# A change to a kernel

A Trainium2 kernel in raw Bass. Each change is traced through the code before it is run; then its result is given, and at the end why.

## The inputs

The reference program's inputs, by name, type and shape:

~~~text
x: float32 [4, 512, 512]
ctx_512: float32 [4, 512, 128]
mask_SxS2_bk1: bool [512, 512]
mask_BxS2_bf0: bool [4, 512]
L0_xattn_Wq: float32 [128, 128]
L0_xattn_bq: float32 [128]
L0_xattn_Wk: float32 [128, 128]
L0_xattn_bk: float32 [128]
L0_ffn_router_w: float32 [512, 8]
L0_ffn_gate_up_w: float32 [8, 512, 512]
L0_ffn_down_w: float32 [8, 256, 512]
L0_ffn_shared_gate_w: float32 [512, 256]
L0_ffn_shared_up_w: float32 [512, 256]
L0_ffn_shared_down_w: float32 [256, 512]
~~~

## The kernel

This version passes the check below. Parts that the changes do not touch are left out, as marked.

~~~python
import numpy as np
import concourse.bass as bass
from concourse import mybir
from contextlib import ExitStack
P = 128
B, S, D, H = 4, 512, 512, 128
T = B * S
TILES = T // P
RT = S // P
KC = D // P
E, K, I = 8, 2, 256
IC = I // P
SHARED = 0
CH = 2
ROUTED = (K * T + E * (P - 1)) // P
JOBS = TILES + ROUTED
EPS = 1e-5
SCALING = float(H) ** -0.5
BIG = 3e38
MASKED = -1e30
SCRATCH = 2048
XS = 4
X2S = 6
TS = 3
LAG = 2
AHEAD = 2
ROW = D + E
CHUNKS = 3 * (E + 1)
EARLY = 3 * (E - 1)
NC = K * TILES
BOUNDS = (0, 2, 3, 5, 7, 9, 11, 13, 14, 15, 16, 17, 18, 19, 20, 21, 21)
BIAS = 8
CAREFUL = 8
READY = EARLY + 1
LAST = CHUNKS - 3
PARTS = ((0, 8), (8, 16), (16, 24), (24, 28), (28, NC))
FIRST = TILES - LAG
def build(nc, x, ctx, mask, kpad, wq, bq, wk, bk, router_w, gate_up_w, down_w, sg_w, su_w, sd_w, out):
    f32r = mybir.dt.float32r
    f32, bf16, f16, i32, u8 = mybir.dt.float32, mybir.dt.bfloat16, mybir.dt.float16, mybir.dt.int32, mybir.dt.uint8
    ALU, ACT, X = mybir.AluOpType, mybir.ActivationFunctionType, mybir.AxisListType.X
    x_t = x.rearrange("b (r p) d -> (b r) p d", p=P)
    out_t = out.rearrange("(t p) d -> t p d", p=P)
    xn_dram = nc.dram_tensor("xn_rows", (T, ROW), f32, kind="Internal").ap()
    xn_t = xn_dram.rearrange("(t p) d -> t p d", p=P)
    stack = ExitStack()
    with stack:
        def sem(name):
            return stack.enter_context(nc.semaphore(name))
        def sems(name, n=XS):
            return [sem(f"{name}{i}") for i in range(n)]
        top_of = [(nc.sbuf_base + 31) // 32 * 32]
        size = {f32: 4, f32r: 4, bf16: 2, f16: 2, i32: 4, u8: 1}
        def at(offset, name, shape, dt=f32):
            return nc.alloc_sbuf_tensor_at(name, shape, dt, offset=offset, align_bytes=32)
        def new(name, shape, dt=f32):
            offset = top_of[0]
            top_of[0] = (offset + int(np.prod(shape[1:])) * size[dt] + 31) // 32 * 32
            assert top_of[0] <= nc.sbuf_usable_end
            return at(offset, name, shape, dt)
        def here():
            return top_of[0]
        gu_hi_at = here()
        gu_hi = new("gu_hi", [P, E + 1, KC, 2 * I], f32r)
        dn_hi_at = here()
        dn_hi = new("dn_hi", [P, E + 1, IC, D], f32r)
        gu_lo_at = here()
        gu_lo = new("gu_lo", [P, E + 1, KC, 2 * I], bf16)
        dn_lo_at = here()
        dn_lo = new("dn_lo", [P, E + 1, IC, D], bf16)
        ctx_in = at(gu_hi_at + 6 * 8192, "ctx_in", [P, TILES, H])
        qkT = at(gu_hi_at + 7 * 8192, "qkT", [P, 2 * T])
        ctxT = at(dn_hi_at + 6 * 4096, "ctxT", [P, 2, S])
        mask_pen = at(dn_hi_at + 7 * 4096, "mask_pen", [P, RT, S], bf16)
        kpad_pen = at(dn_hi_at + 8 * 4096, "kpad_pen", [P, B, S], bf16)
        mask_in = at(gu_lo_at + 6 * 4096, "mask_in", [P, RT, S], u8)
        kpad_in = at(gu_lo_at + 6 * 4096 + 2048, "kpad_in", [P, B, S], u8)
        xn = at(gu_lo_at + 7 * 4096, "xn", [P, XS, D])
        wqk = at(dn_lo_at + 6 * 2048, "wqk", [P, 2, H])
        wqkT = at(dn_lo_at + 6 * 2048 + 1024, "wqkT", [P, 2, H])
        pen = at(dn_lo_at + 7 * 2048, "pen", [P, XS, S], bf16)
        pen1 = at(gu_lo_at + 6 * 4096, "pen1", [P, RT, S], bf16)
        x_hi_at = here()
        x_hi = new("x_hi", [P, TS, KC, P], f32r)
        x_lo_at = here()
        x_lo = new("x_lo", [P, TS, KC, P], f32r)
        x_bf_at = here()
        x_bf = new("x_bf", [P, TS, KC, P], bf16)
        h = new("h", [P, 2, I])
        h_hi = new("h_hi", [P, 2, IC, P], f32r)
        h_lo = new("h_lo", [P, 2, IC, P], f32r)
        h_bf = new("h_bf", [P, 2, IC, P], bf16)
        stage = new("stage", [P, 3, CH, D])
        x2_at = here()
        x2 = new("x2", [P, X2S, D])
        xin_at = here()
        xin = new("xin", [P, XS, D])
        new("xg_end", [P, XS * E])
        y = at(x2_at, "y", [P, XS, D])
        xg = at(xin_at, "xg", [P, XS, ROW])
        arena = [x2_at + XS * D * 4]
        def old(name, shape, dt=f32):
            offset = arena[0]
            arena[0] = (offset + int(np.prod(shape[1:])) * size[dt] + 31) // 32 * 32
            assert arena[0] <= xin_at + XS * D * 4
            return at(offset, name, shape, dt)
        oh = old("oh", [P, K, TILES * E])
        eq_at = arena[0]
        eq = old("eq", [P, TILES, E])
        lgs = old("lgs", [P, TILES, E])
        both = at(eq_at, "both", [P, K, TILES * E])
        both2_at = arena[0]
        both2 = old("both2", [P, K, TILES * E])
        hole = at(both2_at, "hole", [P, ROUTED])
        as_large = at(both2_at, "as_large", [P, 2, E, E])
        place = old("place", [P, TILES, E])
        other = at(arena[0], "other", [P, XS - 1, ROUTED])
        larger = at(arena[0], "larger", [P, 2, E, E])
        cmp = old("cmp", [P, E, TILES])
        ecmp = at(x2_at + XS * D * 4, "ecmp", [P, ROUTED, E], bf16)
        G = old("G", [P, ROUTED, NC], f16)
        R = old("R", [P, ROUTED, NC], f16)
        OB = [at(gu_hi_at + 8 * 8192 + 2 * P * first, f"OB{first}", [P, P, end - first], f16) for first, end in PARTS]
        rows_wide = at(x_hi_at + 2048, "rows_wide", [P, P, NC // 4], f16)
        jobs_wide = at(dn_hi_at + 8 * 4096, "jobs_wide", [P, ROUTED, NC], f16)
        ident = new("ident", [P, P])
        ones = new("ones", [P, P], bf16)
# ... lines 128 to 139 left out
        efl = new("efl", [P, ROUTED])
        ohs = at(x_bf_at + 1024, "ohs", [P, (TILES + 2) * E], bf16)
        p8 = at(x_bf_at + 1024 + 288, "p8", [P, TILES, E])
        top = new("top", [P, K, TILES])
        best = new("best", [P, TILES])
# ... lines 145 to 171 left out
        spent = new("spent", [P, 1])
        zeros = at(x2_at + (X2S - 1) * D * 4, "zeros", [P, D])
        qT = qkT[:, 0:T]
        kT = qkT[:, T:2 * T]
        bank = [stack.enter_context(nc.psum_tensor(f"bank{i}", [P, 512], f32)) for i in range(8)]
# ... lines 177 to 184 left out
        def ps_g(n):
            return bank[0] if n >= TILES - 1 and n % 2 else bank[4]
        def ps_y(n):
            return bank[1] if n >= FIRST - 1 and n % 2 else bank[6]
        def pen_of(t):
            return pen1[:, t % RT, :] if t // RT == 1 else pen[:, t % XS, :]
        def ps_hT(n):
            return bank[7] if n == TILES - 1 else bank[5]
        def rows_T(n):
            src = ps_xT[n % 2 if n >= TILES else 0]
            return src[:].rearrange("p (k t) -> p k t", k=KC)
        ld_w, ld_b, ld_ctx0, ld_ctx1, ld_ctx, ld_mask, ld_rw = (
            sem("ld_w"), sem("ld_b"), sem("ld_ctx0"), sem("ld_ctx1"), sem("ld_ctx"), sem("ld_mask"), sem("ld_rw"))
        ld_x, ld_st, st_xn, st_y = sems("ld_x"), sems("ld_st", 3), sems("st_xn"), sems("st_y", X2S)
        gt_xg, add_y = sems("gt_xg"), sems("add_y")
        st_trash, st_p8 = sem("st_trash"), sem("st_p8")
        c_ident, c_half, c_table, zero_s = sem("c_ident"), sem("c_half"), sem("c_table"), sem("zero_s")
        hi_s, lo_s, lolast_s, rwhi_s, rwlo_s = sem("hi_s"), sem("lo_s"), sem("lolast_s"), sem("rwhi_s"), sem("rwlo_s")
        bq_ready, wT_ps, wT_ready, ctxT_ps, ctxT_ready, proj_ps, proj_ready = (
            sem("bq_ready"), sem("wT_ps"), sem("wT_ready"), sem("ctxT_ps"), sem("ctxT_ready"), sem("proj_ps"),
            sem("proj_ready"))
        pen_ready, pens_s, pen_s = sem("pen_ready"), sem("pens_s"), sem("pen_s")
        score_ps, raw_s, max_s, nbias_s, exp_s, rinv_s, x2_s = (
            sem("score_ps"), sem("raw_s"), sem("max_s"), sem("nbias_s"), sem("exp_s"), sem("rinv_s"), sem("x2_s"))
        bn1_s, bn2_s, mv1_s, mv2_s, ve_s, rstd_s, nrstd_s, nmr_s, xn_s = (
            sem("bn1_s"), sem("bn2_s"), sem("mv1_s"), sem("mv2_s"), sem("ve_s"), sem("rstd_s"), sem("nrstd_s"), sem("nmr_s"), sem("xn_s"))
        xT_ps, xhi_s, xbf_s, xlo_s, logit_ps = (
            sem("xT_ps"), sem("xhi_s"), sem("xbf_s"), sem("xlo_s"), sem("logit_ps"))
        g_ps, act_s, sm_s, h_s, hT_ps, hhi_s, hbf_s, hlo_s, y_ps, y_s = (
            sem("g_ps"), sem("act_s"), sem("sm_s"), sem("h_s"), sem("hT_ps"), sem("hhi_s"), sem("hbf_s"), sem("hlo_s"),
            sem("y_ps"), sem("y_s"))
        lgs_s, pexp_s, p8_s, oh_s, ohs_s, rank_ps, G_s, R_s, OB_s, map_ps, wide_s, expert_s, row_s, table_s, scatter_s, need_s = (
            sem("lgs_s"), sem("pexp_s"), sem("p8_s"), sem("oh_s"), sem("ohs_s"), sem("rank_ps"), sem("G_s"), sem("R_s"),
            sem("OB_s"), sem("map_ps"), sem("wide_s"), sem("expert_s"), sem("row_s"), sem("table_s"), sem("scatter_s"), sem("need_s"))
        pool_step, dve_step, ylast_s = sem("pool_step"), sem("dve_step"), sem("ylast_s")
        block = stack.enter_context(nc.Block())
        gu_src = gate_up_w.rearrange("e (k p) f -> e p k f", p=P)
        dn_src = down_w.rearrange("e (k p) d -> e p k d", p=P)
        def third(pair, c):
            place, i = c // 3, c % 3
            return pair[0][:, place, CH * i:CH * (i + 1), :] if i < 2 else pair[1][:, place]
        def chunks(s):
            return range(BOUNDS[s], BOUNDS[s + 1])
        def stored_xn(t):
            return 16 * (t // XS + 1)
        def stored_y(t):
            return 16 * (t // X2S + 1)
        @block.sync
        def _(sp):
            ctx_rows = ctx.rearrange("b (r p) h -> p (b r) h", p=P)
            sp.dma_start(wqk[:, 0, :], wq).then_inc(ld_w, 16)
            sp.dma_start(wqk[:, 1, :], wk).then_inc(ld_w, 16)
            sp.dma_start(ctx_in[:, 0:RT], ctx_rows[:, 0:RT]).then_inc(ld_ctx0, 16)
            for t in range(AHEAD):
                sp.dma_start(xin[:, t, :], x_t[t]).then_inc(ld_x[t], 16)
            for i in range(2):
                for half, w in enumerate((sg_w, su_w)):
                    sp.dma_start(stage[:, i, :, half * I:(half + 1) * I],
                                 w.rearrange("(k p) f -> p k f", p=P)[:, CH * i:CH * (i + 1), :]).then_inc(ld_st[i], 16)
            sp.dma_start(ctx_in[:, RT:2 * RT], ctx_rows[:, RT:2 * RT]).then_inc(ld_ctx1, 16)
            for t in range(AHEAD, XS):
                sp.dma_start(xin[:, t, :], x_t[t]).then_inc(ld_x[t], 16)
            sp.dma_start(rw[:], router_w.rearrange("(k p) e -> p k e", p=P)).then_inc(ld_rw, 16)
            sp.dma_start(stage[:, 2], sd_w.rearrange("(k p) d -> p k d", p=P)).then_inc(ld_st[2], 16)
            sp.dma_start(ctx_in[:, 2 * RT:], ctx_rows[:, 2 * RT:]).then_inc(ld_ctx, 16)
            def weights(c):
                expert, i = c // 3 - 1, c % 3
                sp.wait_ge(lo_s, c - 2)
                src = gu_src[expert, :, CH * i:CH * (i + 1), :] if i < 2 else dn_src[expert]
                sp.dma_start(stage[:, i], src).then_inc(ld_st[i], 16)
            def x_load(t):
                sp.wait_ge(x2_s, t - XS + 1)
                sp.dma_start(xin[:, t % XS, :], x_t[t]).then_inc(ld_x[t % XS], 16)
            def xn_store(t):
                sp.wait_ge(xn_s, t + 1)
                sp.dma_start(xn_t[t][:, 0:D], xn[:, t % XS, :]).then_inc(st_xn[t % XS], 16)
            def y_store(t):
                sp.wait_ge(y_s, t + 1)
                sp.dma_start(out_t[t], x2[:, t % X2S, :]).then_inc(st_y[t % X2S], 16)
            for s in range(TILES):
                if s + XS < TILES:
                    x_load(s + XS)
                for c in chunks(s)[0:1]:
                    weights(c + 3)
                if 0 <= s - LAG - 1 < TILES - LAG - 2:
                    y_store(s - LAG - 1)
                for c in chunks(s)[1:]:
                    weights(c + 3)
                xn_store(s)
# ... lines 274 to 281 left out
        def _(pool):
            steps = [0]
            def then(ins):
                steps[0] += 1
                ins.then_inc(pool_step, 1)
                pool.wait_ge(pool_step, steps[0])
            g = nc.gpsimd
            def iota(dst, pattern, base_, mult):
                return g.iota(dst, pattern=pattern, base=base_, channel_multiplier=mult,
                              allow_small_or_imprecise_dtypes=True)
            then(g.memset(ident[:], 0.0))
# ... lines 293 to 305 left out
            g.memset(ones[:], 1.0)
            g.memset(below[:], 1.0)
            then(g.memset(triangle[:], 1.0))
            g.affine_select(out=below[:], in_=below[:], compare_op=ALU.is_gt, fill=0.0, base=0,
                            pattern=[[1, E], [-1, E]], channel_multiplier=0)
            g.affine_select(out=triangle[:], in_=triangle[:], compare_op=ALU.is_gt, fill=0.0, base=0,
                            pattern=[[1, P]], channel_multiplier=-1).then_inc(c_table, 1)
            def inv_std(r, first, end, number):
                g.tensor_scalar(ve[:, r, first:end], mv[:, r, first:end, 1], EPS, None, ALU.add).then_inc(ve_s, 1)
                pool.wait_ge(ve_s, number)
                g.tensor_tensor(rstd[:, r, first:end], ve[:, r, first:end], mhalf[:, first:end], ALU.pow).then_inc(rstd_s, 1)
            def negated_std(t):
                r = (t - AHEAD) % XS
                g.tensor_scalar(nrstd[:, r:r + 1], rstd[:, r, 1:2], -1.0, None, ALU.mult).then_inc(nrstd_s, 1)
            def first_inv_std(t):
                pool.wait_ge(mv1_s, t + 1)
                inv_std((t - AHEAD) % XS, 1, 2, t + 1)
            def pair_inv_std(s):
                if s + AHEAD < TILES:
                    pool.wait_ge(mv1_s, s + AHEAD + 1)
                pool.wait_ge(mv2_s, s + 1)
                inv_std(s % XS, 0, 2 if s + AHEAD < TILES else 1, s + AHEAD + 1)
                pool.wait_ge(rstd_s, s + AHEAD + 1)
                if s < TILES - 1:
                    g.tensor_scalar(nmr[:, s % XS:s % XS + 1], mv[:, s % XS, 0, 0:1], rstd[:, s % XS, 0:1], -1.0,
                                    ALU.mult, ALU.mult).then_inc(nmr_s, 1)
                if BIAS <= s + AHEAD < TILES:
                    negated_std(s + AHEAD)
            def penalty(t):
                pool.wait_ge(max_s, t - XS + 1)
                g.tensor_tensor(pen[:, t % XS, :], mask_pen[:, t % RT, :], kpad_pen[:, t // RT, :],
                                ALU.add).then_inc(pen_s, 1)
            def low_part(c):
                pool.wait_ge(hi_s, c + 1)
                g.tensor_tensor(third((gu_lo, dn_lo), c), stage[:, c % 3], third((gu_hi, dn_hi), c).bitcast(f32),
                                ALU.subtract).then_inc(lo_s, 1)
            first_inv_std(0)
            low_part(0)
            first_inv_std(1)
            def clear_spare_rows():
                g.memset(zeros[:], 0.0).then_inc(zero_s, 1)
                pool.wait_ge(zero_s, 1)
                g.dma_start(out_t[TILES:TILES + XS].rearrange("r p d -> p r d"),
                            zeros[:].unsqueeze(1).to_broadcast([P, XS, D])).then_inc(st_trash, 16)
            def late_low(c):
                if c % 3 < 2:
                    t = TILES - XS + c % 3
                    pool.wait_ge(st_xn[t % XS], stored_xn(t))
                    pool.wait_ge(xT_ps, t + 1)
                else:
                    pool.wait_ge(max_s, TILES)
                low_part(c)
            for s in range(TILES):
                if s == TILES - 1:
                    late_low(EARLY)
                if s == 0:
                    pair_inv_std(s)
                    pool.wait_ge(pens_s, 2)
                    low_part(1)
                    clear_spare_rows()
                elif s == 1:
                    pair_inv_std(s)
                    pool.wait_ge(rwhi_s, 1)
                    g.tensor_tensor(rw_lo[:], rw[:], rw_hi[:].bitcast(f32), ALU.subtract).then_inc(rwlo_s, 1)
                    low_part(2)
                else:
                    if s + 2 in range(2 * RT, TILES):
                        penalty(s + 2)
                    for c in chunks(s)[0:1]:
                        low_part(c)
                    pair_inv_std(s)
                    for c in chunks(s)[1:]:
                        low_part(c)
            pool.wait_ge(pexp_s, TILES)
            g.tensor_scalar(p8[:], pexp[:], BIG, 1.0, ALU.min, ALU.add).then_inc(p8_s, 1)
            def gather(n):
                r = n % XS
                if n < TILES + XS:
                    pool.wait_ge(table_s, 1)
                else:
                    pool.wait_ge(h_s, n - XS + 1)
                g.indirect_dma_start(
                    out=xg[:, r, :], out_offset=None, in_=xn_dram,
                    in_offset=bass.IndirectOffsetOnAxis(ap=jgather[:, n - TILES:n - TILES + 1], axis=0),
                    bounds_check=T - 1).then_inc(gt_xg[r], 16)
            def needed(n, d):
                return pool.value_load(jneed[0:1, d - 1, n - TILES:n - TILES + 1], min_val=16,
                                       max_val=16 * (ROUTED // XS + 1))
            def scatter(n):
                r, turn = n % XS, (n - TILES) // XS
                first = n < TILES + 2 * XS - 1
                if n == TILES + 2 * XS - 1:
                    pool.wait_ge(need_s, XS - 1)
                need = [] if first else [needed(n, d) for d in range(1, XS)]
                pool.wait_ge(y_s, n + 1)
                if n == JOBS - 1:
                    pool.wait_ge(ylast_s, 1)
                for d in range(1, XS):
                    if not first:
                        pool.wait_ge(add_y[(n - d) % XS], need[d - 1])
                    elif n - d >= TILES:
                        pool.wait_ge(add_y[(n - d) % XS], 16 * ((n - d - TILES) // XS + 1))
                g.indirect_dma_start(
                    out=out, out_offset=bass.IndirectOffsetOnAxis(ap=jscatter[:, n - TILES:n - TILES + 1], axis=0),
                    in_=y[:, r, :], in_offset=None, bounds_check=T + XS * P - 1, compute_op=ALU.add).then_inc(add_y[r], 16)
            for t in range(TILES - XS, TILES):
                pool.wait_ge(st_xn[t % XS], stored_xn(t))
# ... lines 413 to 429 left out
        def _(act):
            a = nc.scalar
            act.dma_start(bqk[:, 0:1], bq.rearrange("(p o) -> p o", o=1)).then_inc(ld_b, 16)
            act.dma_start(bqk[:, 1:2], bk.rearrange("(p o) -> p o", o=1)).then_inc(ld_b, 16)
            act.dma_start(mask_in[:], mask.rearrange("(r p) s -> p r s", p=P)).then_inc(ld_mask, 16)
            act.dma_start(kpad_in[:].rearrange("p b s -> p (b s)"),
                          kpad.rearrange("b s -> (b s)").partition_broadcast(P)).then_inc(ld_mask, 16)
            def ctx_copy(b):
                act.wait_ge(ctxT_ps, b + 1)
                if b >= 2:
                    act.wait_ge(proj_ps, 2 * (b - 1))
                a.copy(ctxT[:, b % 2, :], ps_ctxT[b][:]).then_inc(ctxT_ready, 1)
            def projection(b, w):
                act.wait_ge(proj_ps, 2 * b + w + 1)
                a.activation((qT, kT)[w][:, b * S:(b + 1) * S], ps_proj[b][w][:], ACT.Identity, bias=bqk[:, w:w + 1],
                             scale=SCALING if w == 0 else 1.0).then_inc(proj_ready, 1)
            def expo(s):
                if s >= BIAS:
                    act.wait_ge(nrstd_s, s + 1 - BIAS)
                    act.wait_ge(max_s, s + 1)
                    a.mul(nbias[:, s % XS:s % XS + 1], rowmax[:, s % XS:s % XS + 1],
                          nrstd[:, (s - AHEAD) % XS:(s - AHEAD) % XS + 1]).then_inc(nbias_s, 1)
                act.wait_ge(nbias_s, s + 1)
                a.activation(ps_score[s % 2][:], ps_score[s % 2][:], ACT.Exp, bias=nbias[:, s % XS:s % XS + 1],
                             scale=rstd[:, (s - AHEAD) % XS, 1:2], accum_out=rowsum[:, s % XS:s % XS + 1]).then_inc(exp_s, 1)
            def high_part(c):
                act.wait_ge(ld_st[c % 3], 16 * (c // 3 + (2 if c % 3 < 2 else 1)))
                a.copy(third((gu_hi, dn_hi), c), stage[:, c % 3]).then_inc(hi_s, 1)
            def half_tanh(n):
                act.wait_ge(g_ps, n + 1)
                if n >= 2:
                    act.wait_ge(hT_ps, n - 1)
                a.activation(h[:, n % 2, :], ps_g(n)[:, 0:I], ACT.Tanh, scale=0.5).then_inc(act_s, 1)
            def x_high(n):
                act.wait_ge(xT_ps, n + 1)
                if n >= TS:
                    act.wait_ge(g_ps, n - TS + 1)
                    act.wait_ge(logit_ps, min(n - TS + 1, TILES))
                a.copy(x_hi[:, n % TS], rows_T(n)).then_inc(xhi_s, 1)
                a.copy(x_bf[:, n % TS], rows_T(n)).then_inc(xbf_s, 1)
            def h_high(n):
                act.wait_ge(hT_ps, n + 1)
                if n >= 2:
                    act.wait_ge(y_ps, n - 1)
                bank_ = ps_hT(n)[:, 0:I].rearrange("p (c t) -> p c t", c=IC)
                a.copy(h_hi[:, n % 2], bank_).then_inc(hhi_s, 1)
                a.copy(h_bf[:, n % 2], bank_).then_inc(hbf_s, 1)
            def chosen_exp(t):
                act.wait_ge(logit_ps, t + 1)
                a.activation(pexp[:, t, :], ps_logit[:, E * t:E * (t + 1)], ACT.Exp, scale=-1.0).then_inc(pexp_s, 1)
            def normal(s):
                act.wait_ge(nmr_s, s + 1)
                if s >= XS:
                    act.wait_ge(st_xn[s % XS], stored_xn(s - XS))
                    act.wait_ge(xT_ps, s - XS + 1)
                a.activation(xn[:, s % XS, :], x2[:, s % X2S, :], ACT.Identity, bias=nmr[:, s % XS:s % XS + 1],
                             scale=rstd[:, s % XS, 0:1]).then_inc(xn_s, 1)
            act.wait_ge(wT_ps, 1)
            a.copy(wqkT[:].rearrange("p w o -> p (w o)"), ps_wT[:, 0:2 * H]).then_inc(wT_ready, 1)
            ctx_copy(0)
            act.wait_ge(ld_b, 32)
            a.mul(bqk[:, 0:1], bqk[:, 0:1], SCALING).then_inc(bq_ready, 1)
            act.wait_ge(bq_ready, 1)
            projection(0, 0)
            projection(0, 1)
            high_part(0)
            def late_high(c):
                if c % 3 < 2:
                    act.wait_ge(score_ps, TILES)
                else:
                    act.wait_ge(pen_s, TILES - 2 * RT)
                high_part(c)
            for s in range(TILES):
                j = s - LAG
                expo(s)
                if s == 0:
                    high_part(1)
                    ctx_copy(1)
                    projection(1, 0)
                else:
                    normal(s - 1)
                if s in (5, 6):
                    projection(2, s - 5)
                if s in (9, 10):
                    projection(3, s - 9)
                if s == 1:
                    projection(1, 1)
                    act.wait_ge(ld_rw, 16)
                    a.copy(rw_hi[:], rw[:]).then_inc(rwhi_s, 1)
                    x_high(0)
                    high_part(2)
                if j >= 0:
                    if s == 2:
                        high_part(3)
                    half_tanh(j)
                    if s != 2:
                        for c in chunks(s)[0:1]:
                            high_part(c)
                    x_high(s - 1)
                    if s < TILES - 1:
                        h_high(j)
                        chosen_exp(j)
                    for c in chunks(s)[1:]:
                        high_part(c)
                    if s in (3, 7):
                        ctx_copy(2 if s == 3 else 3)
                if s == TILES - 2:
                    late_high(EARLY)
            chosen_exp(FIRST - 1)
            h_high(FIRST - 1)
            x_high(TILES - 1)
            chosen_exp(TILES - 2)
            late_high(EARLY + 1)
            late_high(EARLY + 2)
            act.wait_ge(lgs_s, 2)
            chosen_exp(TILES - 1)
            half_tanh(TILES - 2)
            a.copy(jobs_wide[:], jcolb[:].unsqueeze(2).to_broadcast([P, ROUTED, NC])).then_inc(wide_s, 1)
            a.copy(rows_wide[:], iotap[:].unsqueeze(2).to_broadcast([P, P, NC // 4])).then_inc(wide_s, 1)
            half_tanh(TILES - 1)
            act.wait_ge(c_half, 1)
            a.activation(spent[:], mhalf[:, 0:1], ACT.Silu)
            act.wait_ge(map_ps, len(PARTS))
            late_high(EARLY + 3)
            def silu(n):
                e = act.value_load(jexpert[0:1, n - TILES:n - TILES + 1], min_val=1, max_val=E)
                act.wait_ge(g_ps, n + 1)
                act.wait_ge(hT_ps, n - 1)
                a.activation(h[:, n % 2, :], ps_g(n)[:, 0:I], ACT.Silu,
                             scale=xg[:, n % XS, bass.ds(e + (D - 1), 1)]).then_inc(act_s, 1)
# ... lines 560 to 577 left out
        def _(dve):
            v = nc.vector
            def x_stats(t):
                r = (t - AHEAD) % XS
                dve.wait_ge(ld_x[t % XS], 16 * (t // XS + 1))
                v.bn_stats(bn[:, r, 1, :], xin[:, t % XS, :]).then_inc(bn1_s, 1)
            def x_mean(t):
                r = (t - AHEAD) % XS
                dve.wait_ge(bn1_s, t + 1)
                v.bn_aggr(mv[:, r, 1, :], bn[:, r, 1, :]).then_inc(mv1_s, 1)
            def x2_stats(t):
                dve.wait_ge(x2_s, t + 1)
                v.bn_stats(bn[:, t % XS, 0, :], x2[:, t % X2S, :]).then_inc(bn2_s, 1)
            def x2_mean(t):
                dve.wait_ge(bn2_s, t + 1)
                v.bn_aggr(mv[:, t % XS, 0, :], bn[:, t % XS, 0, :]).then_inc(mv2_s, 1)
            def raw_scores(t):
                dve.wait_ge(score_ps, t + 1)
                dve.wait_ge(mv1_s, t + 1)
                v.scalar_tensor_tensor(ps_score[t % 2][:], xin[:, t % XS, :], mv[:, (t - AHEAD) % XS, 1, 0:1],
                                       ps_score[t % 2][:], ALU.subtract, ALU.mult).then_inc(raw_s, 1)
            def mask_and_max(t):
                dve.wait_ge(raw_s, t + 1)
                if t < 2 * RT:
                    dve.wait_ge(pens_s, t // RT + 1)
                else:
                    dve.wait_ge(pen_s, t - 2 * RT + 1)
                v.tensor_tensor_reduce(out=ps_score[t % 2][:], in0=ps_score[t % 2][:], in1=pen_of(t), scale=1.0,
                                       scalar=MASKED / 2, op0=ALU.add, op1=ALU.max,
                                       accum_out=rowmax[:, t % XS:t % XS + 1]).then_inc(max_s, 1)
            def neg_max(t):
                dve.wait_ge(max_s, t + 1)
                dve.wait_ge(rstd_s, t + 1)
                v.tensor_scalar(nbias[:, t % XS:t % XS + 1], rowmax[:, t % XS:t % XS + 1],
                                rstd[:, (t - AHEAD) % XS, 1:2], -1.0, ALU.mult, ALU.mult).then_inc(nbias_s, 1)
            def inv_sum(t):
                dve.wait_ge(exp_s, t + 1)
                v.reciprocal(rinv[:, t % XS:t % XS + 1], rowsum[:, t % XS:t % XS + 1]).then_inc(rinv_s, 1)
            def residual(t):
                dve.wait_ge(rinv_s, t + 1)
                if t >= X2S:
                    dve.wait_ge(st_y[t % X2S], stored_y(t - X2S))
                elif t == X2S - 1:
                    dve.wait_ge(st_trash, 16)
                v.scalar_tensor_tensor(x2[:, t % X2S, :], ps_score[t % 2][:], rinv[:, t % XS:t % XS + 1],
                                       xin[:, t % XS, :], ALU.mult, ALU.add).then_inc(x2_s, 1)
            def x_low(n):
                dve.wait_ge(xbf_s, n + 1)
                if n >= TS:
                    dve.wait_ge(g_ps, n - TS + 1)
                    dve.wait_ge(logit_ps, min(n - TS + 1, TILES))
                v.tensor_tensor(x_lo[:, n % TS], rows_T(n), x_hi[:, n % TS].bitcast(f32), ALU.subtract).then_inc(xlo_s, 1)
            def h_low(n):
                dve.wait_ge(hbf_s, n + 1)
                if n >= 2:
                    dve.wait_ge(y_ps, n - 1)
                v.tensor_tensor(h_lo[:, n % 2], ps_hT(n)[:, 0:I].rearrange("p (c t) -> p c t", c=IC),
                                h_hi[:, n % 2].bitcast(f32), ALU.subtract).then_inc(hlo_s, 1)
            def gated_shared(n):
                dve.wait_ge(act_s, n + 1)
                v.scalar_tensor_tensor(h[:, n % 2, :], h[:, n % 2, :], 1.0, ps_g(n)[:, 0:I], ALU.add,
                                       ALU.mult).then_inc(sm_s, 1)
                dve.wait_ge(sm_s, n + 1)
                v.scalar_tensor_tensor(h[:, n % 2, :], ps_g(n)[:, I:2 * I], 0.5, h[:, n % 2, :], ALU.mult,
                                       ALU.mult).then_inc(h_s, 1)
            def y_shared(n):
                dve.wait_ge(y_ps, n + 1)
                dve.wait_ge(xn_s, n + 1)
                v.tensor_tensor(x2[:, n % X2S, :], ps_y(n)[:], x2[:, n % X2S, :], ALU.add).then_inc(y_s, 1)
            def penalties(b):
                dve.wait_ge(pen_ready, 2)
                v.tensor_tensor((pen, pen1)[b][:], mask_pen[:], kpad_pen[:, b, :].unsqueeze(1).to_broadcast([P, RT, S]),
                                ALU.add).then_inc(pens_s, 1)
            x_stats(0)
            x_mean(0)
            dve.wait_ge(ld_mask, 32)
            v.tensor_scalar(mask_pen[:], mask_in[:], MASKED, None, ALU.mult).then_inc(pen_ready, 1)
            v.tensor_scalar(kpad_pen[:], kpad_in[:], MASKED, None, ALU.mult).then_inc(pen_ready, 1)
            penalties(0)
            for s in range(TILES):
                j = s - LAG
                raw_scores(s)
                mask_and_max(s)
                if s < BIAS:
                    neg_max(s)
                if s == 0:
                    x_stats(1)
                    x_mean(1)
                elif s == 1:
                    penalties(1)
                else:
                    x_low(j)
                if LAG <= s < TILES - AHEAD:
                    x_stats(s + AHEAD)
                if j >= 1:
                    h_low(j - 1)
                if LAG <= s < TILES - AHEAD:
                    x_mean(s + AHEAD)
                inv_sum(s)
                residual(s)
                if s == TILES - 1:
                    x2_stats(s)
                    x2_mean(s)
                if j >= 0:
                    gated_shared(j)
                if s < TILES - 1:
                    x2_stats(s)
                    if j >= 1:
                        y_shared(j - 1)
                    x2_mean(s)
                    if s < LAG:
                        x_stats(s + AHEAD)
                        x_mean(s + AHEAD)
            steps = [0]
            def then(ins):
                steps[0] += 1
                ins.then_inc(dve_step, 1)
                dve.wait_ge(dve_step, steps[0])
            def wide(column, shape):
                return column.unsqueeze(2).to_broadcast(shape)
            def fetch(part, first, end):
                dve.wait_ge(logit_ps, end)
                if part == 0:
                    dve.wait_ge(pexp_s, end)
                    dve.wait_ge(st_y[(TILES - X2S) % X2S], stored_y(TILES - X2S))
                else:
                    dve.wait_ge(pexp_s, end - 1)
                    dve.wait_ge(st_y[(TILES - X2S + 1) % X2S], stored_y(TILES - X2S + 1))
                v.tensor_copy(lgs[:, first:end, :].rearrange("p t e -> p (t e)"), ps_logit[:, E * first:E * end]).then_inc(lgs_s, 1)
                dve.wait_ge(lgs_s, part + 1)
            def choose(k, first, end):
                n = end - first
                src = lgs[:, first:end, :]
                ids = idx8[:].unsqueeze(1).to_broadcast([P, n, E])
                chosen = oh[:, k].rearrange("p (t e) -> p t e", e=E)[:, first:end, :]
                then(v.tensor_reduce(top[:, k, first:end], src, X, ALU.max))
                then(v.tensor_tensor(eq[:, first:end, :], src, wide(top[:, k, first:end], [P, n, E]), ALU.is_equal))
                then(v.tensor_tensor(eq[:, first:end, :], eq[:, first:end, :], ids, ALU.mult))
                then(v.tensor_reduce(best[:, first:end], eq[:, first:end, :], X, ALU.max))
                then(v.tensor_tensor(chosen, ids, wide(best[:, first:end], [P, n, E]), ALU.is_equal))
                if k == 0:
                    then(v.scalar_tensor_tensor(src, chosen, -BIG, src, ALU.mult, ALU.add))
            def sum_of_choices(first, end):
                v.tensor_tensor(ohs[:, (first + 1) * E:(end + 1) * E], oh[:, 0, first * E:end * E], oh[:, 1, first * E:end * E],
                                ALU.add).then_inc(ohs_s, 1)
            def clear_ends():
                dve.wait_ge(g_ps, FIRST)
                dve.wait_ge(logit_ps, FIRST)
                v.memset(ohs[:, 0:E], 0.0)
                v.memset(ohs[:, (TILES + 1) * E:], 0.0)
            def choose_both(first, end):
# ... lines 729 to 733 left out
                then(v.tensor_tensor(as_large[:], seen, own, ALU.is_ge))
                then(v.tensor_tensor(as_large[:], as_large[:], below[:].unsqueeze(1).to_broadcast([P, n, E, E]), ALU.mult))
                then(v.tensor_tensor(larger[:], larger[:], as_large[:], ALU.max))
                then(v.tensor_reduce(eq[:, first:end, :], larger[:], X, ALU.add))
                v.tensor_scalar(ohs[:, (first + 1) * E:(end + 1) * E].rearrange("p (t e) -> p t e", e=E),
                                eq[:, first:end, :], float(K), None, ALU.is_lt).then_inc(ohs_s, 1)
                for k in range(K):
                    v.tensor_scalar(oh[:, k].rearrange("p (t e) -> p t e", e=E)[:, first:end, :], eq[:, first:end, :],
                                    float(k), None, ALU.is_equal).then_inc(oh_s, 1)
            def last_normal():
                t = TILES - 1
                dve.wait_ge(rstd_s, t + AHEAD + 1)
                dve.wait_ge(st_xn[t % XS], stored_xn(t - XS))
                dve.wait_ge(xT_ps, t - XS + 1)
                v.tensor_scalar(xn[:, t % XS, :], x2[:, t % X2S, :], mv[:, t % XS, 0, 0:1], rstd[:, t % XS, 0:1],
                                ALU.subtract, ALU.mult).then_inc(xn_s, 1)
            def weights_of_choices():
                dve.wait_ge(p8_s, 1)
                v.reciprocal(p8[:], p8[:]).then_inc(p8_s, 1)
            def count():
                dve.wait_ge(rank_ps, 1)
                then(v.tensor_tensor(cmp[:], wide(ps_rank[:, TILES * E:], [P, E, TILES]), k128[:].unsqueeze(1).to_broadcast([P, E, TILES]), ALU.is_gt))
                then(v.tensor_reduce(ntile[:, 4:], cmp[:], X, ALU.add))
                then(v.tensor_tensor_scan(base[:], ones[:, 0:E], ntile[:, 3:3 + E], 0.0, ALU.mult, ALU.add))
                then(v.scalar_tensor_tensor(place[:], base[:].unsqueeze(1).to_broadcast([P, TILES, E]), float(P),
                                            ps_rank[:, 0:TILES * E].rearrange("p (t e) -> p t e", e=E), ALU.mult, ALU.add))
            def place_of_choice():
                dve.wait_ge(oh_s, K)
                then(v.tensor_tensor(both2[:], oh[:], place[:].rearrange("p t e -> p (t e)").unsqueeze(1).to_broadcast(
                    [P, K, TILES * E]), ALU.mult))
                with nc.allow_low_precision("whole numbers"):
                    then(v.tensor_reduce(slot[:], both2[:].rearrange("p k (t e) -> p (k t) e", e=E), X, ALU.add))
                v.tensor_scalar(job[:], slot[:], 7, None, ALU.logical_shift_right)
                then(v.tensor_scalar(row[:], slot[:], P - 1, None, ALU.bitwise_and))
                then(v.tensor_copy(jobf[:], job[:]))
                v.tensor_copy(rowf[:], row[:]).then_inc(row_s, 1)
            def job_of_choice():
                dve.wait_ge(wide_s, 2)
                v.tensor_tensor(G[:], jobs_wide[:], jobf[:].unsqueeze(1).to_broadcast([P, ROUTED, NC]),
                                ALU.is_equal).then_inc(G_s, 1)
                dve.wait_ge(G_s, 1)
                v.tensor_tensor(R[:], G[:], tokens[:].unsqueeze(1).to_broadcast([P, ROUTED, NC]), ALU.mult).then_inc(R_s, 1)
            def row_of_choice(part):
                first, end = PARTS[part]
                n = end - first
                dve.wait_ge(row_s, 1)
                v.tensor_tensor(OB[part][:], rows_wide[:, :, 0:n], rowf[:, first:end].unsqueeze(1).to_broadcast([P, P, n]),
                                ALU.is_equal).then_inc(OB_s, 1)
            def job_experts():
                then(v.tensor_tensor(ends[:], base[:], ntile[:, 4:], ALU.add))
                then(v.tensor_tensor(ecmp[:], wide(jcol[:], [P, ROUTED, E]),
                                     ends[:].unsqueeze(1).to_broadcast([P, ROUTED, E]), ALU.is_ge))
                then(v.tensor_reduce(efl[:], ecmp[:], X, ALU.add))
                then(v.tensor_scalar(jexpert[:], efl[:], float(E - 1), 1.0, ALU.min, ALU.add))
                v.tensor_scalar(jlow[:], jexpert[:, 0:CAREFUL], 3.0, 3.0, ALU.mult, ALU.add).then_inc(expert_s, 1)
            def scatter_waits():
                for d in range(1, XS):
                    then(v.tensor_tensor(other[:, d - 1, d:], efl[:, d:], efl[:, 0:ROUTED - d], ALU.not_equal))
                    v.scalar_tensor_tensor(jneed[:, d - 1, d:], other[:, d - 1, d:], 16.0, turns16[:, 0:ROUTED - d],
                                           ALU.mult, ALU.add).then_inc(need_s, 1)
            def rows_to_gather():
                dve.wait_ge(map_ps, len(PARTS))
                v.tensor_scalar(jgather[:], ps_map, -1.0, 0.0, ALU.add, ALU.max).then_inc(table_s, 1)
            def rows_to_scatter():
                then(v.tensor_scalar(hole[:], ps_map, 0.0, None, ALU.is_equal))
                then(v.tensor_tensor(hole[:], hole[:], pidx[:, 0:ROUTED], ALU.mult))
                v.scalar_tensor_tensor(jscatter[:], ps_map, -1.0, hole[:], ALU.add, ALU.add).then_inc(scatter_s, 1)
            def last_low(c):
                if c % 3 < 2:
                    t = TILES - 2 + c % 3
                    dve.wait_ge(st_xn[t % XS], stored_xn(t))
                    dve.wait_ge(xT_ps, t + 1)
                else:
                    dve.wait_ge(max_s, TILES)
                dve.wait_ge(hi_s, c + 1)
                v.tensor_tensor(third((gu_lo, dn_lo), c), stage[:, c % 3], third((gu_hi, dn_hi), c).bitcast(f32),
                                ALU.subtract).then_inc(lolast_s, 1)
# ... lines 811 to 838 left out
            def gated(n):
                e = dve.value_load(jexpert[0:1, n - TILES:n - TILES + 1], min_val=1, max_val=E)
                dve.wait_ge(act_s, n + 1)
                v.scalar_tensor_tensor(h[:, n % 2, :], ps_g(n)[:, I:2 * I], xg[:, n % XS, bass.ds(e + (D - 1), 1)],
                                       h[:, n % 2, :], ALU.mult, ALU.mult).then_inc(h_s, 1)
            def y_routed(n):
                dve.wait_ge(y_ps, n + 1)
                if n < TILES + XS:
                    dve.wait_ge(st_y[n % XS], 16 * ((TILES - 1 - n % XS) // X2S + 1))
                else:
                    dve.wait_ge(add_y[n % XS], 16 * ((n - TILES) // XS))
                v.tensor_copy(y[:, n % XS, :], ps_y(n)[:]).then_inc(y_s, 1)
# ... lines 851 to 869 left out
        def _(pe):
            tn = nc.tensor
            def ctx_transpose(b):
                pe.wait_ge((ld_ctx0, ld_ctx1, ld_ctx, ld_ctx)[b], 16)
                if b == 1:
                    pe.wait_ge(wT_ready, 1)
                elif b:
                    pe.wait_ge(proj_ready, 3 * (b - 1))
                for r in range(RT):
                    last = tn.transpose(ps_ctxT[b][:, r * P:(r + 1) * P], ctx_in[:, b * RT + r, :], ident[:])
                last.then_inc(ctxT_ps, 1)
            def projection(b, w):
                pe.wait_ge(ctxT_ready, b + 1)
                if b == 0:
                    pe.wait_ge(wT_ready, 1)
                elif w:
                    pe.wait_ge(proj_ready, 2 if b == 1 else 2 * b + 1)
                tn.matmul(ps_proj[b][w][:], wqkT[:, w, :], ctxT[:, b % 2, :], start=True, stop=True).then_inc(proj_ps, 1)
            def scores(t):
                pe.wait_ge(proj_ready, 2 * (t // RT + 1))
                if t >= 2:
                    pe.wait_ge(x2_s, t - 1)
                tn.matmul(ps_score[t % 2][:], qT[:, t * P:(t + 1) * P], kT[:, (t // RT) * S:(t // RT + 1) * S], start=True,
                          stop=True).then_inc(score_ps, 1)
            def xn_transpose(t):
                pe.wait_ge(xn_s, t + 1)
                if t:
                    pe.wait_ge(xbf_s, t)
                    pe.wait_ge(xlo_s, t)
                for k in range(KC):
                    last = tn.transpose(ps_xT[0][:, k * P:(k + 1) * P], xn[:, t % XS, k * P:(k + 1) * P], ident[:])
                last.then_inc(xT_ps, 1)
# ... lines 902 to 916 left out
            def gate_up_high(n, e):
                pe.wait_ge(xhi_s, n + 1)
                if n == TILES - 1:
                    pe.wait_ge(x2_s, n)
                elif n > TILES + 1:
                    pe.wait_ge(h_s, n - 1)
                elif n:
                    pe.wait_ge(h_s, min(n, TILES))
                for k in range(KC):
                    tn.matmul(ps_g(n)[:], x_hi[:, n % TS, k, :], gu_hi[:, e, k, :], start=(k == 0), stop=False)
            def gate_up_low(n, e):
                pe.wait_ge(xbf_s, n + 1)
                for k in range(KC):
                    tn.matmul(ps_g(n)[:], x_bf[:, n % TS, k, :], gu_lo[:, e, k, :], start=False, stop=False)
            def logit_product(t, i):
                dst = ps_logit[:, E * t:E * (t + 1)]
                x_part = x_hi if i < KC else x_lo
                last = tn.matmul(dst, x_part[:, t % TS, i % KC, :], rw_hi[:, i % KC, :], start=(i == 0),
                                 stop=(i == 2 * KC - 1))
                if i < KC:
                    tn.matmul(dst, x_bf[:, t % TS, i, :], rw_lo[:, i, :], start=False, stop=False)
                if i == 2 * KC - 1:
                    last.then_inc(logit_ps, 1)
            def gate_up_low_and_logits(n, e):
                pe.wait_ge(pexp_s, n)
                pe.wait_ge(xbf_s, n + 1)
                for k in range(KC):
                    logit_product(n, k)
                    tn.matmul(ps_g(n)[:], x_bf[:, n % TS, k, :], gu_lo[:, e, k, :], start=False, stop=False)
# ... lines 946 to 961 left out
            def gate_up_rest(n, e):
                pe.wait_ge(xlo_s, n + 1)
                for k in range(KC):
                    last = tn.matmul(ps_g(n)[:], x_lo[:, n % TS, k, :], gu_hi[:, e, k, :], start=False, stop=(k == KC - 1))
                last.then_inc(g_ps, 1)
            def h_transpose(n):
                pe.wait_ge(h_s, n + 1)
                if n == TILES:
                    pe.wait_ge(hlo_s, n - 1)
                    pe.wait_ge(hbf_s, n - 1)
                elif n and n != TILES - 1:
                    pe.wait_ge(hlo_s, n)
                    pe.wait_ge(hbf_s, n)
                for c in range(IC):
                    last = tn.transpose(ps_hT(n)[:, c * P:(c + 1) * P], h[:, n % 2, c * P:(c + 1) * P], ident[:])
                last.then_inc(hT_ps, 1)
            def down(n, e):
                pe.wait_ge(hhi_s, n + 1)
                if n == FIRST - 1:
                    pe.wait_ge(x2_s, TILES)
                elif n >= FIRST:
                    pe.wait_ge(y_s, n - 1)
                elif n:
                    pe.wait_ge(y_s, n)
                for c in range(IC):
# ... lines 987 to 994 left out
            def ranks():
                pe.wait_ge(ohs_s, 2)
                pe.wait_ge(c_table, 1)
                tn.matmul(ps_rank, ones[:], ohs[:, 0:(TILES + 1) * E], start=True, stop=False)
                for d in range(2, TILES + 1):
                    tn.matmul(ps_rank[:, d * E:], ones[:], ohs[:, E:(TILES + 2 - d) * E], start=False, stop=False)
                last = tn.matmul(ps_rank, triangle[:], ohs[:, E:], start=False, stop=True)
                last.then_inc(rank_ps, 1)
            def job_rows(part):
                first, end = PARTS[part]
                pe.wait_ge(OB_s, part + 1)
                for i in range(first, end):
                    last = tn.matmul(ps_map, OB[part][:, :, i - first], R[:, :, i], start=(i == 0), stop=(i == NC - 1))
                last.then_inc(map_ps, 1)
            def keep_busy(count, spare=bank[2]):
                for _ in range(count):
                    tn.transpose(spare[:, 0:P], ident[:], ident[:])
# ... lines 1012 to 1028 left out
            for s in range(TILES):
                j = s - LAG
                if j >= 0:
                    gate_up_high(j, SHARED)
# ... lines 1033 to 1055 left out
                if 1 <= j < FIRST - 1:
                    down_and_logits(j - 1, SHARED, j)
                elif j >= 1:
                    down(j - 1, SHARED)
                if 0 <= j < FIRST - 1:
# ... lines 1061 to 1095 left out
            def x_transpose(n):
                pe.wait_ge(gt_xg[n % XS], 16 * ((n - TILES) // XS + 1))
                if n > TILES + 1:
                    pe.wait_ge(xbf_s, n - 1)
                    pe.wait_ge(xlo_s, n - 1)
                elif n == TILES:
                    pe.wait_ge(xbf_s, TILES)
                    pe.wait_ge(xlo_s, TILES)
                for k in range(KC):
                    last = tn.transpose(ps_xT[n % 2][:, k * P:(k + 1) * P], xg[:, n % XS, k * P:(k + 1) * P], ident[:])
                last.then_inc(xT_ps, 1)
            pe.wait_ge(expert_s, 1)
            x_transpose(TILES)
            before = None
            for n in range(TILES, JOBS):
                e = pe.value_load(jexpert[0:1, n - TILES:n - TILES + 1], min_val=0, max_val=E)
# ... lines 1112 to 1129 left out
_INS = ['x', 'ctx_512', 'mask_SxS2_bk1', 'mask_BxS2_bf0', 'L0_xattn_Wq', 'L0_xattn_bq', 'L0_xattn_Wk',
        'L0_xattn_bk', 'L0_ffn_router_w', 'L0_ffn_gate_up_w', 'L0_ffn_down_w', 'L0_ffn_shared_gate_w',
        'L0_ffn_shared_up_w', 'L0_ffn_shared_down_w']
def kernel(**inputs):
# ... lines 1134 to 1137 left out
    for name in _INS:
        a = np.ascontiguousarray(inputs[name])
        arrays[f"in_{name}"] = a
        args.append(nc.dram_tensor(f"in_{name}", a.shape, mybir.dt.from_np(a.dtype), kind="ExternalInput").ap())
    args.append(nc.dram_tensor("out_rows", (T + XS * P, D), mybir.dt.float32, kind="ExternalOutput").ap())
# ... lines 1143 to 1146 left out
~~~

## The check

Each version is built for the chip and then run in the instruction-level simulator with its race detector on. The run must end, and the outputs must be finite and agree with the reference within bounds. A version can fail by a data race, a semaphore race, a deadlock, NaN or inf, wrong values, a read of memory that it has not written, or a refusal by the build. The simulator fills memory that was never written with NaN and refuses most reads of bytes that still belong to an earlier tile.

## Change 1, to the kernel above

~~~diff
--- before.py
+++ after.py
@@ -74,7 +74,7 @@
         mask_pen = at(dn_hi_at + 7 * 4096, "mask_pen", [P, RT, S], bf16)
         kpad_pen = at(dn_hi_at + 8 * 4096, "kpad_pen", [P, B, S], bf16)
         mask_in = at(gu_lo_at + 6 * 4096, "mask_in", [P, RT, S], u8)
-        kpad_in = at(gu_lo_at + 6 * 4096 + 2048, "kpad_in", [P, B, S], u8)
+        kpad_in = at(gu_lo_at + 5 * 4096, "kpad_in", [P, B, S], u8)
         xn = at(gu_lo_at + 7 * 4096, "xn", [P, XS, D])
         wqk = at(dn_lo_at + 6 * 2048, "wqk", [P, 2, H])
         wqkT = at(dn_lo_at + 6 * 2048 + 1024, "wqkT", [P, 2, H])
@@ -217,6 +217,7 @@
             sem("lgs_s"), sem("pexp_s"), sem("p8_s"), sem("oh_s"), sem("ohs_s"), sem("rank_ps"), sem("G_s"), sem("R_s"),
             sem("OB_s"), sem("map_ps"), sem("wide_s"), sem("expert_s"), sem("row_s"), sem("table_s"), sem("scatter_s"), sem("need_s"))
         pool_step, dve_step, ylast_s = sem("pool_step"), sem("dve_step"), sem("ylast_s")
+        kpad_s = sem("kpad_s")
         block = stack.enter_context(nc.Block())
         gu_src = gate_up_w.rearrange("e (k p) f -> e p k f", p=P)
         dn_src = down_w.rearrange("e (k p) d -> e p k d", p=P)
@@ -332,6 +333,7 @@
                 if BIAS <= s + AHEAD < TILES:
                     negated_std(s + AHEAD)
             def penalty(t):
+                pool.wait_ge(kpad_s, 1)
                 pool.wait_ge(max_s, t - XS + 1)
                 g.tensor_tensor(pen[:, t % XS, :], mask_pen[:, t % RT, :], kpad_pen[:, t // RT, :],
                                 ALU.add).then_inc(pen_s, 1)
@@ -340,6 +342,7 @@
                 g.tensor_tensor(third((gu_lo, dn_lo), c), stage[:, c % 3], third((gu_hi, dn_hi), c).bitcast(f32),
                                 ALU.subtract).then_inc(lo_s, 1)
             first_inv_std(0)
+            pool.wait_ge(pens_s, 2)
             low_part(0)
             first_inv_std(1)
             def clear_spare_rows():
@@ -359,15 +362,18 @@
                 if s == TILES - 1:
                     late_low(EARLY)
                 if s == 0:
+                    low_part(1)
                     pair_inv_std(s)
-                    pool.wait_ge(pens_s, 2)
-                    low_part(1)
-                    clear_spare_rows()
                 elif s == 1:
                     pair_inv_std(s)
                     pool.wait_ge(rwhi_s, 1)
                     g.tensor_tensor(rw_lo[:], rw[:], rw_hi[:].bitcast(f32), ALU.subtract).then_inc(rwlo_s, 1)
                     low_part(2)
+                    clear_spare_rows()
+                elif s == 2:
+                    pair_inv_std(s)
+                    for c in chunks(s):
+                        low_part(c)
                 else:
                     if s + 2 in range(2 * RT, TILES):
                         penalty(s + 2)
@@ -505,6 +511,8 @@
                 if s == 0:
                     high_part(1)
                     ctx_copy(1)
+                    act.wait_ge(ld_mask, 32)
+                    a.mul(kpad_pen[:, 2:, :], kpad_in[:, 2:, :], MASKED).then_inc(kpad_s, 1)
                     projection(1, 0)
                 else:
                     normal(s - 1)
@@ -519,12 +527,9 @@
                     x_high(0)
                     high_part(2)
                 if j >= 0:
-                    if s == 2:
-                        high_part(3)
                     half_tanh(j)
-                    if s != 2:
-                        for c in chunks(s)[0:1]:
-                            high_part(c)
+                    for c in chunks(s)[0:1]:
+                        high_part(c)
                     x_high(s - 1)
                     if s < TILES - 1:
                         h_high(j)
@@ -652,8 +657,9 @@
             x_mean(0)
             dve.wait_ge(ld_mask, 32)
             v.tensor_scalar(mask_pen[:], mask_in[:], MASKED, None, ALU.mult).then_inc(pen_ready, 1)
-            v.tensor_scalar(kpad_pen[:], kpad_in[:], MASKED, None, ALU.mult).then_inc(pen_ready, 1)
+            v.tensor_scalar(kpad_pen[:, 0:2, :], kpad_in[:, 0:2, :], MASKED, None, ALU.mult).then_inc(pen_ready, 1)
             penalties(0)
+            penalties(1)
             for s in range(TILES):
                 j = s - LAG
                 raw_scores(s)
@@ -664,7 +670,8 @@
                     x_stats(1)
                     x_mean(1)
                 elif s == 1:
-                    penalties(1)
+                    x_stats(3)
+                    x_mean(3)
                 else:
                     x_low(j)
                 if LAG <= s < TILES - AHEAD:
@@ -685,9 +692,9 @@
                     if j >= 1:
                         y_shared(j - 1)
                     x2_mean(s)
-                    if s < LAG:
-                        x_stats(s + AHEAD)
-                        x_mean(s + AHEAD)
+                    if s == 0:
+                        x_stats(2)
+                        x_mean(2)
             steps = [0]
             def then(ins):
                 steps[0] += 1
~~~

### Trace

1. The diff in order.
- `kpad_in` moves from `gu_lo_at + 6*4096 + 2048` to `gu_lo_at + 5*4096`.
- New semaphore `kpad_s`.
- `penalty(t)` first waits `kpad_s >= 1`.
- Pool waits `pens_s >= 2` before `low_part(0)`.
- Pool s=0: `low_part(1)` before `pair_inv_std(0)`, with the `pens_s` wait removed there. `clear_spare_rows` moves to the end of s=1. A new s=2 branch puts `pair_inv_std(2)` before chunks 3 and 4.
- Act s=0: wait on `ld_mask`, then `a.mul` into `kpad_pen[:, 2:, :]`.
- Act s=2: `high_part(3)` moves behind `half_tanh(0)`.
- DVE: `kpad_pen` written only for 0:2; `penalties(1)` moves before the loop; `x_stats(3)`, `x_mean(3)` move into s=1 after `neg_max(1)`; the end of s=0 keeps tile 2.

2. The new place of `kpad_in`. One `gu_lo` place is KC*2I*2 = 4096 bytes, and `kpad_in` is B*S = 2048 bytes. It covers `gu_lo[:, 5, 0:2, :]`, the target of `third` for c = 15. `BOUNDS` gives `chunks(9)` = range(15, 16), so Pool overwrites it at s=9. The readers are the DVE `tensor_scalar` and the new `a.mul`. Can the overwrite pass either? Pool has waited `pens_s >= 2` before `low_part(0)`; `penalties` waits `pen_ready >= 2`, so the DVE read has ended. Pool at s=6 runs `penalty(8)`, whose `pool.wait_ge(kpad_s, 1)` covers the Act read. Both precede s=9. The other printed aliases of `gu_lo` lie in places 6 and 7; lines 128 to 139 are left out. Closed by those two waits.

3. Why the old place could not stay. `pen1` takes 4*512*2 = 4096 bytes, all of place 6, so `penalties(1)` would overwrite the old `kpad_in` before Act reads it. Now it overwrites only `mask_in`, whose reader increments `pen_ready` first; the wait for 2 covers that read. `pen1` is last read by `mask_and_max(7)`. Chunk 18, the first to write place 6 of `gu_lo`, comes at s=12, after `penalty(14)` waited `max_s >= 11`.

4. Who writes `kpad_pen`? Rows 0 and 1 (bytes 0 to 2047) come from DVE, and `penalties(0)` and `penalties(1)` read just those after `pen_ready >= 2`. Rows 2 and 3 come from Act. `penalty(t)` runs for t = 8 to 15, so `t // RT` is 2 or 3, behind `kpad_s`. `mask_pen` in `penalty` was finished before `pens_s` reached 2. The later reuse by `jobs_wide` sits in Act order after `late_high(EARLY + 2)`, which waits `pen_s >= 8`. No byte is read unwritten.

5. Is the new `a.mul` legal and right? It reads uint8 SBUF, writes bf16 SBUF and multiplies by an immediate. The Trainium skill's ScalarE page says that a multiply by a constant runs on this engine with FP32 internal compute, and -1e30 fits fp32 and bf16. It states no rule on uint8 input for this engine. Zero gives a signed zero, one gives -1e30, as on DVE. The input is covered by `act.wait_ge(ld_mask, 32)`, with both DMAs in that count. The PSUM banks are untouched.

6. Semaphore total: the printed names add to 103, plus `kpad_s` = 104, under the 256 on the core, of which some are reserved. `kpad_s` has one increment and waits for 1 only. `pens_s` still gets two, both from DVE.

7. Start-up waits. Can `pens_s >= 2` on Pool stop the start? DVE needs `ld_x[0]` and `ld_mask`, both issued without waits, to reach `penalties(1)`; no Pool step past `first_inv_std(0)` is needed, and that stands ahead of the wait. Then `low_part(0)` needs `hi_s >= 1`, from Act's `high_part(0)`. `first_inv_std(1)` needs `mv1_s >= 2`: DVE s=0 runs `neg_max(0)` on `rstd_s >= 1`, already given, then `x_mean(1)`.

8. Pool s=0. `low_part(1)` needs `hi_s >= 2`: Act `expo(0)` needs `nbias_s >= 1` from `neg_max(0)`, then `high_part(1)` with `ld_st[1] >= 32` from the prologue. Nothing there needs `pair_inv_std(0)`. After it, `pair_inv_std(0)` needs `mv1_s >= 3` and `mv2_s >= 1`, both at the end of DVE s=0. Progress.

9. DVE s=1. `x_stats(3)` uses r = (3-2)%4 = 1 and `xin[:, 3]`, loaded in SP's prologue. The mean order is still tiles 0, 1, 2, 3, so `bn1_s >= 4` and `mv1_s` 4 agree. `raw_scores(1)` uses r = 3, so the slots differ. `xin[:, 3]` is rewritten by `x_load(7)` after `x2_s >= 4`; `residual(3)` lies behind the bn read, and `x_mean(3)` waited `bn1_s >= 4`. Pool's `pair_inv_std(1)` needs `mv1_s >= 4`, now met earlier. At s=2 `x_stats(4)` takes over, so no tile is lost.

10. `clear_spare_rows` at Pool s=1. `zeros` is x2 slot 5, first written by `residual(5)`, which waits `st_trash >= 16`. The DMA waits `zero_s`. Pool gets there after `low_part(2)`, which needs `hi_s >= 3`: Act s=1 `normal(0)`, `x_high(0)`, `high_part(2)`; `nmr_s >= 1` came from s=0. No step of this chain needs tile 5. The later scatters stand behind `y_s`, hence behind DVE's `residual(5)`.

11. s=2, the most tangled reorder. Pool `pair_inv_std(2)` needs `mv2_s >= 3`; DVE reaches `x2_mean(2)` only after `gated_shared(0)`, which needs `act_s >= 1` from `half_tanh(0)`, which needs `g_ps >= 1`. Does that chain need chunk 3? The product for n=0 uses place SHARED = 0, chunks 0 and 1, and `xlo_s >= 1` from `x_low(0)` in DVE s=2. `neg_max(2)` before it needs `rstd_s >= 3`, given at Pool s=0. The PE lines 1033 to 1055 are partly hidden, so a wait there cannot be read. Act then runs `high_part(3)` with `ld_st[0] >= 48` from SP's `weights(3)`, gated by `lo_s >= 1`. Pool's `low_part(3)` needs `hi_s >= 4`, then chunk 4 needs 5, with `weights(4)` gated by `lo_s >= 2`. Each chunk occurs once on both engines: 0 and 1, 2, 3 and 4, then `chunks(3)` = 5, 6. `penalty` starts at s=6, so the s=2 branch drops nothing.

12. SP in a middle trip: s=2 `weights(6)` and `weights(7)` wait `lo_s` 4 and 5, given by Pool s=2, which does not wait on those DMAs. Last trips are untouched.

13. Weighing. No fault found. The riskiest new access is Act's late read of `kpad_in` against Pool's write of chunk 15; `pool.wait_ge(kpad_s, 1)` in `penalty(8)` closes it. What is left is the hidden PE waits around s=2 and the uint8 input of `a.mul`. The forecast is that the version passes.

Verdict before the run: it passes the check (chance of passing: 88 in 100).

### Result

The version passed the check. It also gave the right result on a Trainium2 chip.

## Why change 1 passed

A near version read memory that it had not written, or went out of bounds:

~~~text
RuntimeError: Attempt to read data for sbuf tensor kpad_in_59 (id: 16) accessed memory that's potentially conflicting with
  - pen1_64 (line 55, 
~~~

From that version to this one:

~~~diff
--- before.py
+++ after.py
@@ -75,5 +75,5 @@
         kpad_pen = at(dn_hi_at + 8 * 4096, "kpad_pen", [P, B, S], bf16)
         mask_in = at(gu_lo_at + 6 * 4096, "mask_in", [P, RT, S], u8)
-        kpad_in = at(gu_lo_at + 6 * 4096 + 2048, "kpad_in", [P, B, S], u8)
+        kpad_in = at(gu_lo_at + 5 * 4096, "kpad_in", [P, B, S], u8)
         xn = at(gu_lo_at + 7 * 4096, "xn", [P, XS, D])
         wqk = at(dn_lo_at + 6 * 2048, "wqk", [P, 2, H])
~~~

The place most easily broken is the lifetime of `kpad_in`. The change moves the conversion of rows 2 and 3 from DVE to Act's `a.mul(kpad_pen[:, 2:, :], kpad_in[:, 2:, :], MASKED)` and runs `penalties(1)` before the loop. `penalties(1)` fills `pen1`, 4*512*2 = 4096 bytes at `gu_lo_at + 6 * 4096`. It waits only for `pen_ready`, which counts the two DVE reads.

The near version differs only in keeping `kpad_in` at `gu_lo_at + 6 * 4096 + 2048`, the second half of `pen1`. Its message names a read of `kpad_in` that conflicts with `pen1`. Of the two printed readers it must be the `a.mul`: the DVE read has ended before `penalties(1)` starts, while `expo(0)`, ahead of the `a.mul`, waits for the `nbias_s` that `neg_max(0)` raises behind `penalties(1)` in DVE order. In the kernel before the change one DVE instruction read all of `kpad_in` and incremented `pen_ready`, so the overlap was safe.

The line `kpad_in = at(gu_lo_at + 5 * 4096, ...)` removes the overlap. The next writer of those 2048 bytes is Pool's `low_part(15)` at s=9. It follows `penalty(8)` at s=6 with `pool.wait_ge(kpad_s, 1)`, which ends the Act read, and `pool.wait_ge(pens_s, 2)`, which ends the DVE read.

The rule, from the message and the code's offsets: bytes may be reused only once the new write is ordered behind every reader, on each engine.

The trace in hindsight. The forecast was right. Steps 2 and 3 decided it: step 3 says why the old place fails, and step 2 finds the next writer, chunk 15 at s=9, and the wait before it.

Step 2 is false in "lie in places 6 and 7": `xn` is 4*512*4 = 8192 bytes from place 7, so the aliases lie in places 6, 7 and 8. Place 5 stays free of them, so the argument holds.

Step 5 left the uint8 input of `a.mul` open; the right result on the chip settles it for this kernel only on the inputs that were run. Step 11 rested on left-out PE lines; the pass shows no deadlock there.

To carry over. When part of a read moves to another engine, look for buffers laid over the same bytes: a wait that counted the old reader does not cover the new one, so move the buffer or see that its next writer is ordered behind the new reader.
